# Selective-scan context mixer, ternary MLP, masked attention and routed experts

A Trainium2 kernel in raw Bass, and a series of changes to it. Each change is traced through the code, then its result is given.

The kernel projects context tokens to keys and values, runs a gated selective scan, and adds a ternary-weight MLP, masked attention and a top-8 expert stage to the residual `xres`. Each engine has its own instruction stream, and named semaphores order every exchange between streams. `run_steps` staggers pipeline stages over tiles, straight for the first and the draining steps and in a `Fori` loop for any between. The 32 key and value groups are computed by `kv` on `pe` and copied out of PSUM by `act` (groups 0 to 9 and 20 to 31) or `dve` (10 to 19), and `wait_kv` turns a group number into counts of `kv_act` and `kv_dve`. SBUF regions and the eight PSUM banks are reused between phases.

## The inputs

The reference program's inputs, by name, type and shape:

~~~text
x: float32 [4, 256, 256]
ctx_1024: float32 [4, 256, 128]
mask_BxS2_bf1: bool [4, 256]
g_xattn: float32 [2]
g_ffn: float32 [2]
L0_xattn_in_proj_w: float32 [256, 128]
L0_xattn_conv_w: float32 [256, 1, 4]
L0_xattn_conv_b: float32 [256]
L0_xattn_x_proj_w: float32 [40, 256]
L0_xattn_dt_proj_w: float32 [256, 8]
L0_xattn_dt_proj_b: float32 [256]
L0_xattn_A_log: float32 [256, 16]
L0_xattn_D: float32 [256]
L0_ffn_c_fc: float32 [256, 1024]
L0_ffn_c_proj: float32 [256, 1024]
L1_xattn_Wq: float32 [256, 2048]
L1_xattn_Wk: float32 [128, 1024]
L1_xattn_Wv: float32 [128, 1024]
L1_xattn_Wo: float32 [2048, 256]
L1_ffn_gate_w: float32 [64, 256]
L1_ffn_w_gate: float32 [64, 256, 128]
L1_ffn_w_up: float32 [64, 256, 128]
L1_ffn_w_down: float32 [64, 128, 256]
~~~

## The kernel

This version passes the check below. Parts that the changes do not touch are left out, as marked.

~~~python
from contextlib import ExitStack
import concourse.bass as bass
from concourse import mybir
F32 = mybir.dt.float32
BF16 = mybir.dt.bfloat16
U32 = mybir.dt.uint32
U8 = mybir.dt.uint8
ALU = mybir.AluOpType
ACT = mybir.ActivationFunctionType
AX = mybir.AxisListType
P = 128
NB, L, DM = 4, 256, 256
NT = NB * L // P
T = NB * L
DC = 128
ND = 2
NST, NTAP, RANK = 16, 4, 8
NPROJ = RANK + 2 * NST
HID = 1024
NH, NKV, HD = 16, 8, 128
NE, TOPK, CAP, FE = 64, 8, 128, 128
REC = DM + 2 * TOPK + 1
EPS = 1e-5
ROUND = 12582912.0
SLOTW = 3 * DM
NSLOT = 32
PRE = 10
WCOLS = NSLOT * SLOTW
KVCOL = WCOLS - 2 * NKV * T
def wait(eng, sem, value):
    if isinstance(value, int) and value <= 0:
        return
    eng.wait_ge(sem, value)
def run_steps(eng, count, unroll, stages, cuts=(), first=None):
    depth = max(lag for lag, _ in stages)
    def straight(steps):
        for s in steps:
            for lag, fn in stages:
                t = s - lag
                if 0 <= t < count:
                    fn(t, t % unroll, t // unroll, t)
    up = lambda n: -(-n // unroll) * unroll
    at = 0
    for end in (*cuts, count):
        head = min(first if first is not None else at + up(depth + (unroll if at == 0 else 0)), end)
        straight(range(at, head))
        if head < end:
            with eng.Fori(0, (end - head) // unroll) as i:
                for base in range(head, end, 1)[:unroll]:
                    for lag, fn in stages:
                        r = (base - lag) % unroll
                        fn(i * unroll + (base - lag), r, i + (base - lag - r) // unroll, base - lag)
        at = end
    straight(range(count, count + depth))
# ... lines 55 to 57 left out
):
    stack = ExitStack()
    with stack:
        sem = lambda name: stack.enter_context(nc.semaphore(name))
        sbuf = lambda name, shape, dt=F32: stack.enter_context(nc.sbuf_tensor(name, shape, dt))
        NREC = NE * CAP
        xg_dram = nc.dram_tensor("dispatched", [NREC + T * TOPK, REC], F32, kind="Internal").ap()
        yk_dram = nc.dram_tensor("expert_out", [T * TOPK + NREC, DM], F32, kind="Internal").ap()
# ... lines 66 to 82 left out
        NTMP = 23000
        NTAIL = 2700
# ... lines 85 to 87 left out
            def take(cols, dt=F32, parts=P):
                n = cols if dt in (F32, U32) else (cols + 1) // 2 if dt == BF16 else (cols + 3) // 4
                a = at[0]
                at[0] += n
                assert at[0] <= size, (at[0], size)
                v = area[0:parts, a:a + n]
                return v if dt == F32 else v.bitcast(dt)
# ... lines 95 to 159 left out
        tail = carver(tmp[:, NTMP - NTAIL:NTMP], NTAIL)
        xT = v2(tail(ND * T), ND)
        xn3 = v2(tail(2 * DM), 2)
        st3, mv3, rs3 = tail(16), tail(8), tail(4)
        ab = carver(tmp, NTMP - NTAIL)
        vbuf = ab(2 * 2 * HD).rearrange("p (m s d) -> p m s d", m=2, s=2)
        Pn = ab(2 * 512).rearrange("p (r a s) -> p r a s", r=2, a=2)
        qTh = ab(2 * 2 * L).rearrange("p (m u t) -> p m u t", m=2, u=2)
        sm = ab(2 * 512).rearrange("p (r a s) -> p r a s", r=2, a=2)
        pe_ = ab(2 * 512).rearrange("p (r a s) -> p r a s", r=2, a=2)
        pT = ab(2 * 512).rearrange("p (r a s) -> p r a s", r=2, a=2)
        attT = ab(4 * L).rearrange("p (m u t) -> p m u t", m=2, u=2)
        wq_sb = ab(2 * ND * 2 * HD).rearrange("p (m c d) -> p m c d", m=2, c=ND)
        wo_sb = v2(ab(NH * DM), NH)
        mx, nm, sume, rc = v2(ab(4), 2), v2(ab(4), 2), v2(ab(4), 2), v2(ab(4), 2)
        mask_sb = ab(NB * L, U8)
        maskb = v2(ab(NB * L), NB)
        mask_now = ab(L)
        valid = ab(NB)
        rec = v2(ab(2 * REC), 2)
        xTr = v2(ab(DM), ND)
        rp = v2(ab(2 * NE), 2)
        oh = v2(ab(2 * TOPK * NE), 2)
        ohp = ab(TOPK * NE)
        fl = v2(ab(2 * NE), 2)
        cum = ab(NE)
        idxu = v2(ab(2 * TOPK, U32), 2)
        posk = ab(TOPK)
# ... lines 188 to 196 left out
        sil = v2(ra(2 * FE), 2)
        hh = v2(ra(2 * FE), 2)
        hT = v2(ra(2 * CAP), 2)
        ysb = v2(ra(8 * DM), 8)
        wsl = v2(ra(8), 8)
        msc = v2(ra(8 * 2), 8)
        junk = v2(ra(2 * 16), 2)
        row = v2(ra(8, U32), 8)
        yall = v2(weights[:, 0:4 * TOPK * DM], 4)
        ysum = v2(ra(2 * DM), 2)
        initrec = sbuf("initrec", [P, REC])
        zeros = sbuf("zeros", [P, 1024])
        ps = stack.enter_context(nc.psum_tensor("ps", [P, 8 * 512], F32))
        bank = lambda k, n=1: ps[:, 512 * k:512 * (k + n)]
        ld_ctx, ld_small, ld_x, ld_kv = sem("ld_ctx"), sem("ld_small"), sem("ld_x"), sem("ld_kv")
        ld_vec = sem("ld_vec")
        ld_gates, ld_mask, ld_mlp = sem("ld_gates"), sem("ld_mask"), sem("ld_mlp")
        ld_wo, ld_preA, ld_preB = sem("ld_wo"), sem("ld_preA"), sem("ld_preB")
        init_done = sem("init_done")
        consts, sel_done = sem("consts"), sem("sel_done")
        tanh_done = sem("tanh_done")
        ctxT_ps, smallT_ps, ctxT_sb, smallT_sb = sem("ctxT_ps"), sem("smallT_ps"), sem("ctxT_sb"), sem("smallT_sb")
        xin_ps, upad_sb, conv_done, u_sb = sem("xin_ps"), sem("upad_sb"), sem("conv_done"), sem("u_sb")
        xdbl_ps, xdbl_sb, split_done, stacked = sem("xdbl_ps"), sem("xdbl_sb"), sem("split_done"), sem("stacked")
        dt_ps, dt_done = sem("dt_ps"), sem("dt_done")
# ... lines 222 to 263 left out
        yk_ld = [sem(f"yk_ld{r}") for r in range(4)]
        ysum_done, out_done, stored = sem("ysum_done"), sem("out_done"), sem("stored")
        block = stack.enter_context(nc.Block())
        NCONST = 18
        NKVG = 2 * NKV * T // 512
        KV_DVE = range(10, 20)
        def wait_kv(eng, g):
            by_dve = sum(i in KV_DVE for i in range(g + 1))
            wait(eng, kv_dve, by_dve)
            wait(eng, kv_act, g + 1 - by_dve)
        def kv_place(g):
            n, h = (g % 16) // 2, g % 2
            at = 2 + g % 2 if g < 20 else 2 - g % 2 if g < 26 else 1
            return (kT if g < 16 else vS)[:, n, 512 * h:512 * h + 512], bank(at)
        NU = 2 * NKV
        run_units = lambda eng, stages: run_steps(eng, NB * NU, NU, stages, first=NU)
        def tile_at(step, h, fn):
            return step - h, lambda t, r, q, low: fn(h, q, 2 * q + h) if r == h else None
        @block.sync
        def _(sp):
            sp.dma_start(ctxn, ctx_tokens.rearrange("b (h p) c -> p (b h) c", p=P)).then_inc(ld_ctx, 16)
            sp.dma_start(in_n, in_proj_w.rearrange("(e p) c -> p e c", p=P)).then_inc(ld_ctx, 16)
            sp.dma_start(xres[:, :, :], x.rearrange("b (h p) d -> p (b h) d", p=P)).then_inc(ld_x, 16)
            sp.dma_start(xp_n[0:NPROJ, :], x_proj_w).then_inc(ld_small, 16)
            sp.dma_start(dtp_n, dt_proj_w.rearrange("(e p) r -> p e r", p=P)).then_inc(ld_small, 16)
# ... lines 289 to 296 left out
            sp.dma_start(xg_dram[0:NREC, :].rearrange("(e c) f -> c e f", c=CAP),
                         initrec[:, :].unsqueeze(1).to_broadcast([P, NE, REC])).then_inc(init_done, 16)
            ykz = yk_dram[0:T * TOPK, :].rearrange("(p i r) d -> p i (r d)", p=P, r=4)
            sp.dma_start(ykz, zeros[:, :].unsqueeze(1).to_broadcast([P, T * TOPK // P // 4, 4 * DM])
                         ).then_inc(init_done, 16)
            sp.wait_ge(ctxT_ps, 2)
            sp.wait_ge(dt_ps, 4)
            sp.wait_ge(split_done, 3)
            sp.wait_ge(conv_done, 2)
            for w, src in enumerate((c_fc, c_proj)):
                sp.dma_start(v2(wraw[:, w], ND), src.rearrange("(c p) h -> p c h", p=P)).then_inc(ld_mlp, 16)
            def load_experts(e, slot, signal):
                dst = weights[:, bass.ds(slot * SLOTW, 2 * SLOTW)]
                gu = dst[:, 0:4 * DM].rearrange("p (w g f) -> p w g f", g=2, f=FE)
                for g, w in enumerate((w_gate, w_up)):
                    sp.dma_start(gu[:, :, g, :], w[bass.ds(e, 2)].rearrange("a (c p) f -> p (a c) f", p=P)
                                 ).then_inc(signal, 16)
                sp.dma_start(v2(dst[:, 4 * DM:], 2), w_down[bass.ds(e, 2)].rearrange("a p f -> p a f")
                             ).then_inc(signal, 16)
            wq_cols = Wq.rearrange("(c p) n -> p c n", p=P)
            def load_wq(t, r, q, low):
                if r % 2:
                    return
                j = r // 2
                if low >= 4:
                    sp.wait_ge(q_ps, NKV * q + j - 1)
                sp.dma_start(wq_sb[:, j % 2], wq_cols[:, :, 2 * j * HD:(2 * j + 2) * HD]).then_inc(ld_wq[j % 2], 16)
            sp.wait_ge(x1_done, NB)
            for e in range(0, PRE, 2):
                load_experts(e, e, ld_preA)
            sp.wait_ge(x2_done, NT)
            sp.dma_start(mask_sb, mask.rearrange("b s -> (b s)").partition_broadcast(P)).then_inc(ld_mask, 16)
            sp.dma_start(wo_sb, Wo.rearrange("(h d) n -> d h n", d=HD)).then_inc(ld_wo, 16)
            run_units(sp, [(0, load_wq)])
            sp.wait_ge(x3_done, NB * NKV)
            for e in range(PRE, NSLOT, 2):
                load_experts(e, e, ld_preB)
            sp.wait_ge(init_done, 32)
            sp.wait_ge(dispatched, 16 * NT * TOPK)
            def load_xg(t, r, q, low):
                if r % 2:
                    return
                if low >= 8:
                    sp.wait_ge(xgT_ps, t - 6)
# ... lines 341 to 366 left out
        def _(pool):
            def unit(out_ap, step):
                return pool.affine_select(out=out_ap, in_=out_ap, compare_op=ALU.not_equal, fill=1.0, base=0,
                                          pattern=[[-1, P]], channel_multiplier=1)
            pool.dma_start(cw, conv_w.rearrange("(e p) a k -> p e (a k)", p=P)).then_inc(ld_vec, 16)
            pool.dma_start(cb, conv_b.rearrange("(e p) -> p e", p=P), allow_slow_non_contiguous=True).then_inc(ld_vec, 16)
            pool.dma_start(dtb, dt_proj_b.rearrange("(e p) -> p e", p=P), allow_slow_non_contiguous=True).then_inc(ld_vec, 16)
            pool.dma_start(dsk, D_skip.rearrange("(e p) -> p e", p=P), allow_slow_non_contiguous=True).then_inc(ld_vec, 16)
            pool.dma_start(alog, A_log.rearrange("(e p) n -> p e n", p=P)).then_inc(ld_vec, 16)
            pool.dma_start(gates[:, 0:2], g_xattn.partition_broadcast(P)).then_inc(ld_gates, 16)
            pool.dma_start(gates[:, 2:4], g_ffn.partition_broadcast(P)).then_inc(ld_gates, 16)
            pool.memset(ident[:, :], 0.0).then_inc(consts, 1)
            pool.memset(identb[:, :], 0.0).then_inc(consts, 1)
            pool.wait_ge(consts, 2)
            unit(ident[:, :], 1).then_inc(consts, 1)
            unit(identb[:, :], 1).then_inc(consts, 1)
            pool.memset(upad[:, :, :, 0:NTAP - 1], 0.0).then_inc(consts, 1)
            pool.memset(nhalf[:, :], -0.5).then_inc(consts, 1)
# ... lines 385 to 398 left out
            for e in range(ND):
                pool.memset(dA[:, e].rearrange("p (b l) -> p b l", b=NB)[:, :, 0:1], 0.0).then_inc(sel_done, 1)
            pool.memset(ones[:, :], 1.0).then_inc(consts, 1)
            pool.memset(tri[:, :], 1.0).then_inc(consts, 1)
# ... lines 403 to 410 left out
            pool.iota(empty_row[:, :], [[CAP, NE]], base=T * TOPK + 1, channel_multiplier=1, **io).then_inc(consts, 1)
            pool.memset(initrec[:, 0:DM], 0.0).then_inc(consts, 1)
            pool.memset(initrec[:, DM:DM + TOPK], -1.0).then_inc(consts, 1)
            pool.memset(initrec[:, DM + TOPK:REC - 1], 0.0).then_inc(consts, 1)
            pool.memset(initrec[:, REC - 1:REC], -1.0).then_inc(consts, 1)
            pool.memset(zeros[:, :], 0.0).then_inc(pool_chain, 1)
            pool.wait_ge(pool_chain, 6)
            def prods(t, r, q, low):
# ... lines 419 to 426 left out
            def rstd(src, dst, stats, tmp_count, signal, t):
                pool.wait_ge(stats, t + 1)
                pool.tensor_scalar(dst, src, EPS, None, ALU.add).then_inc(pool_chain, 1)
                tmp_count[0] += 1
                pool.wait_ge(pool_chain, tmp_count[0])
                pool.tensor_tensor(dst, dst, nhalf[:, 0:1], ALU.pow).then_inc(signal, 1)
            chain = [6]
            def rstd2(t, *_):
                r = t % 2
                wait(pool, xn_done, t - 1)
                rstd(mvf[:, 2 * r + 1:2 * r + 2], rsf[:, r:r + 1], st_done, chain, rstd_done, t)
            def square(t, *_):
                pool.wait_ge(relu_done, t + 1)
                wait(pool, qf_done, t - 1)
                pool.tensor_tensor(sq[:, t % 2], rl[:, t % 2], rl[:, t % 2], ALU.mult).then_inc(sq_done, 1)
            def rstd3(t, *_):
                r = t % 2
                wait(pool, xn3_done, t - 1)
                rstd(mv3[:, 2 * r + 1:2 * r + 2], rs3[:, r:r + 1], st3_done, chain, rstd3_done, t)
# ... lines 446 to 453 left out
            def rstd4(h, q, k):
                pool.wait_ge(st4_done, k + 1)
                pool.sem_inc(scatter_go, 1)
                pool.tensor_scalar(rmv[:, h, 2:3], rmv[:, h, 1:2], EPS, None, ALU.add).then_inc(rstd4_sum, 1)
                pool.wait_ge(rstd4_sum, k + 1)
                pool.tensor_tensor(rmv[:, h, 2:3], rmv[:, h, 2:3], nhalf[:, 0:1], ALU.pow).then_inc(rstd4_done, 1)
# ... lines 460 to 472 left out
            pool.wait_ge(x2_done, NT)
            pool.wait_ge(init_done, 32)
            pool.sem_inc(rec_free, 1)
            run_units(pool, [(1, vcopy), tile_at(20, 0, rstd4), tile_at(21, 1, rstd4),
# ... lines 477 to 487 left out
        def _(act):
# ... lines 489 to 491 left out
            act.wait_ge(ld_vec, 16 * 5)
            act.activation(aexp, alog, ACT.Exp).then_inc(a_exp, 1)
            for n in range(2):
                act.wait_ge(ctxT_ps, n + 1)
                act.activation(ctxT[:, 512 * n:512 * n + 512], bank(n), ACT.Copy).then_inc(ctxT_sb, 1)
            act.wait_ge(consts, 5)
            for g in range(4):
                e, h = g // 2, g % 2
                act.wait_ge(xin_ps, g + 1)
                act.activation(upad[:, e, 2 * h:2 * h + 2, NTAP - 1:], v2(bank(4 + g), 2), ACT.Copy).then_inc(upad_sb, 1)
            def kv_evac(*groups):
                for g in groups:
                    act.wait_ge(kv_ps, g + 1)
                    dst, src = kv_place(g)
                    act.activation(dst, src, ACT.Copy).then_inc(kv_act, 1)
            def gate(*tiles):
                for t in tiles:
                    act.activation(zs[:, t], xres[:, t, :], ACT.Silu, bias=nb1[:, t:t + 1],
                                   scale=rs1[:, t:t + 1]).then_inc(zs_done, 1)
# ... lines 511 to 520 left out
            for h in range(2):
                act.wait_ge(xdbl_ps, h + 1)
                act.activation(xdbl[0:NPROJ, 512 * h:512 * h + 512], bank(h)[0:NPROJ, :],
                               ACT.Copy).then_inc(xdbl_sb, 1)
            gate(*range(2, NT))
            for e in range(ND):
# ... lines 527 to 529 left out
            for e in range(ND):
                act.wait_ge(act_sp, 4)
                act.activation(sp_z[:, e], sp_z[:, e], ACT.Exp, scale=-1.0).then_inc(act_sp, 1)
            for e in range(ND):
                act.wait_ge(act_sp, 6)
# ... lines 535 to 538 left out
            def da(t, r, q, low):
                for e in range(ND):
                    m = 2 * t + e
                    wait(act, scan_done, m - 1 if low > 0 or e > 0 else 0)
                    if low == 0:
                        act.wait_ge(dt_done, e + 1)
# ... lines 545 to 547 left out
            def ccopy(t, r, q, low):
                act.wait_ge(c_rdy, t + 1)
                wait(act, prod_done, 2 * t - 2 if low > 1 else 0)
                act.activation(csb[:, r], bank(2, 2), ACT.Copy).then_inc(c_sb, 1)
            run_steps(act, NST, 2, [(0, da), (0, ccopy)])
            act.wait_ge(ld_mlp, 32)
            wait_kv(act, 15)
            for w in range(2):
                act.activation(wneg, wraw[:, w], ACT.Abs, accum_out=wsc[:, w:w + 1]).then_inc(wabs_done, 1)
                act.wait_ge(wabs_done, w + 1)
            act.wait_ge(scale_done, 1)
            for w in (1, 0):
                act.activation(wraw[:, w], wraw[:, w], ACT.Identity, bias=wsc[:, 8:9], scale=wsc[:, 4 + w:5 + w]
                               ).then_inc(wround_done, 1)
            kv_evac(20, 21, 22, 23, 24, 25)
            act.preload_act_table(ACT.Exp)
            for g in range(4):
                act.wait_ge(w2T_ps, g + 1)
                act.activation(w2T[:, 2 * g:2 * g + 2, :].rearrange("p a d -> p (a d)"),
                               bank(6).bitcast(BF16)[:, 0:512], ACT.Copy).then_inc(w2T_sb, 1)
            def x_high(t, *_):
                act.wait_ge(xT_ps, t + 1)
                wait(act, h_ps, t - 1)
                act.activation(xhi[:, t % 2].rearrange("p c t -> p (c t)"), bank(0)[:, 0:DM], ACT.Copy).then_inc(hi_done, 1)
            def x_middle(t, *_):
                act.wait_ge(r1_done, t + 1)
                act.activation(xmid[:, t % 2].rearrange("p c t -> p (c t)"), xr1[:, t % 2], ACT.Copy).then_inc(mid_done, 1)
            def relu(t, *_):
                r = t % 2
                act.wait_ge(h_ps, t + 1)
                wait(act, rs_done, t - 1)
                wait(act, sq_done, t - 1)
                act.activation(rl[:, r], bank(2 + 2 * r, 2), ACT.Relu).then_inc(relu_done, 1)
            def quantise(t, *_):
                r = t % 2
                act.wait_ge(rs_done, t + 1)
                act.wait_ge(sq_done, t + 1)
                wait(act, qb_done, t - 1)
                act.activation(qf[:, r], sq[:, r], ACT.Identity, bias=wsc[:, 8:9],
                               scale=sml[:, 8 * (t % 4) + 3:8 * (t % 4) + 4]).then_inc(qf_done, 1)
            def qT_evac(t, *_):
                act.wait_ge(qT_ps, t + 1)
                wait(act, o_ps, t - 1)
                act.activation(qT[:, t % 2].rearrange("p h t -> p (h t)"), bank(6).bitcast(BF16), ACT.Copy).then_inc(qT_sb, 1)
            def xT3_evac(t, *_):
                act.wait_ge(xT3_ps, t + 1)
                act.activation(xT[:, :, t * P:(t + 1) * P], v2(bank(1)[:, 0:DM], ND), ACT.Copy).then_inc(xT3_sb, 1)
            def last_values(t, *_):
                if t < NKVG - 26:
                    kv_evac(26 + t)
            run_steps(act, NT, NT, [(2, relu), (3, quantise), (6, xT3_evac), (0, x_high), (4, qT_evac), (0, x_middle),
                                    (0, last_values)])
            def q_evac(t, r, q, low):
# ... lines 601 to 604 left out
                if low >= 4:
                    act.wait_ge(s_ps, t - 2)
                act.activation(qTh[:, j % 2].rearrange("p u t -> p (u t)"), bank(6), ACT.Copy).then_inc(q_sb, 1)
            def exps(t, r, q, low):
                r2 = r % 2
# ... lines 610 to 623 left out
            def pv_evac(t, r, q, low):
                j, uu = r // 2, r % 2
                act.wait_ge(pv_ps, t + 1)
                if low >= 4:
                    act.wait_ge(ao_ps, NKV * q + j - 1)
                act.activation(attT[:, j % 2, uu], bank(4)[:, uu * L:(uu + 1) * L], ACT.Copy).then_inc(att_sb, 1)
            def rT_evac(h, q, k):
                act.wait_ge(rT_ps, k + 1)
                if h == 1:
                    act.wait_ge(lg_ps, k)
                act.activation(xTr.rearrange("p c t -> p (c t)"), bank(5)[:, 0:DM], ACT.Copy).then_inc(rT_sb, 1)
            def rexp(h, q, k):
                act.wait_ge(rmax_done, k + 1)
                act.activation(rp[:, h], bank(5)[:, DM:DM + NE], ACT.Exp, bias=rsm[:, h, 0:1],
                               accum_out=rsm[:, h, 1:2]).then_inc(rexp_done, 1)
# ... lines 639 to 641 left out
            def xgT_evac(t, r, q, low):
                act.wait_ge(xgT_ps, t + 1)
                if low >= 2:
                    act.wait_ge(gu_ps, t - 1)
                act.activation(xgT[:, r % 2].rearrange("p c t -> p (c t)"), bank(r % 2)[:, 0:DM], ACT.Copy
                               ).then_inc(xgT_sb, 1)
            def silu(t, r, q, low):
                act.wait_ge(gu_ps, t + 1)
                if low >= 2:
                    act.wait_ge(h_done, t - 1)
                act.activation(sil[:, r % 2], bank(2 + r % 2)[:, 0:FE], ACT.Silu).then_inc(sil_done, 1)
            def hT_evac(t, r, q, low):
                act.wait_ge(hT_ps, t + 1)
                if low >= 2:
                    act.wait_ge(yd_ps, t - 1)
                act.activation(hT[:, r % 2], bank(4 + r % 2)[:, 0:CAP], ACT.Copy).then_inc(hT_sb, 1)
            act.preload_act_table(ACT.Silu)
            run_steps(act, NE, 8, [(0, xgT_evac), (1, silu), (2, hT_evac)])
        @block.tensor
        def _(pe):
# ... lines 662 to 682 left out
            for g in range(4):
                e, h = g // 2, g % 2
                mm(bank(4 + g), inT[:, e * P:(e + 1) * P], ctxT[:, 512 * h:512 * h + 512], True, True).then_inc(xin_ps, 1)
            def kv(g):
                if g == 0:
                    pe.wait_ge(ld_kv, 32)
                if g < 2:
                    pe.wait_ge(smallT_sb, 2)
                else:
                    wait_kv(pe, g - 2 if g < 26 else g - 1)
                n, h = (g % 16) // 2, g % 2
                if g < 16:
                    a, b = wk_sb[:, n * HD:(n + 1) * HD], ctxT[:, 512 * h:512 * h + 512]
                else:
                    a, b = ctxT[:, n * P:(n + 1) * P], wv_sb[:, 512 * h:512 * h + 512]
                mm(kv_place(g)[1], a, b, True, True).then_inc(kv_ps, 1)
            for g in range(10):
                kv(g)
# ... lines 701 to 737 left out
                def fn(t, r, q, low):
                    pe.wait_ge(prod_done, 2 * t + e + 1)
                    for h in range(2):
                        ins = mm(bank(4 + 2 * e + h), ident[:, :], prod[:, e, 512 * h:512 * h + 512], False,
                                 low == NST - 1, skip_group_check=True)
                    ins.then_inc(prod_used, 1)
# ... lines 744 to 746 left out
            pe.wait_ge(c_sb, NST)
            mm(bank(3)[:, 0:2], ones[:, :], wsc[:, 0:2], True, True).then_inc(wsum_ps, 1)
            pe.wait_ge(dbu_done, 2 * NST)
            for g in range(20, 23):
                kv(g)
            pe.wait_ge(yz_done, 2)
            pe.wait_ge(scale_done, 1)
            wait_kv(pe, 22)
            for b in range(NB):
                for h in range(2):
                    for e in range(ND):
                        ins = pe.transpose(bank(b)[:, h * DM + e * P:h * DM + (e + 1) * P],
                                           dtu[:, e, b * L + h * P:b * L + (h + 1) * P], ident[:, :])
                ins.then_inc(yT_ps, 1)
            pe.wait_ge(x1_done, NB)
            for g in range(23, 26):
                kv(g)
            pe.wait_ge(w2_done, 1)
            for g in range(4):
                wait(pe, w2T_sb, g)
                for n in range(2):
                    for c in range(ND):
                        h = 2 * g + n
                        ins = pe.transpose(bank(6).bitcast(BF16)[:, n * DM + c * P:n * DM + (c + 1) * P],
                                           w2q[:, c, h * P:(h + 1) * P], identb[:, :])
                ins.then_inc(w2T_ps, 1)
            pe.wait_ge(w1_done, 1)
            pe.wait_ge(w2T_sb, 4)
            def x_turn(t, *_):
                pe.wait_ge(xn_done, t + 1)
                wait(pe, r1_done, t)
                for c in range(ND):
                    ins = pe.transpose(bank(0)[:, c * P:(c + 1) * P], xn[:, t % 2, c * P:(c + 1) * P], ident[:, :])
                ins.then_inc(xT_ps, 1)
            def hidden(t, *_):
                r = t % 2
                pe.wait_ge(lo_done, t + 1)
                wait(pe, relu_done, t - 1)
                for h in range(2):
                    n = 0
# ... lines 787 to 792 left out
            def q_turn(t, *_):
                pe.wait_ge(qb_done, t + 1)
                wait(pe, qT_sb, t)
                for h in range(HID // P):
                    ins = pe.transpose(bank(6).bitcast(BF16)[:, h * P:(h + 1) * P], qb[:, t % 2, h * P:(h + 1) * P],
                                       identb[:, :])
                ins.then_inc(qT_ps, 1)
            def mlp_out(t, *_):
                pe.wait_ge(qT_sb, t + 1)
                wait(pe, x2_done, t)
                for h in range(HID // P):
                    ins = mm(bank(7)[:, 0:DM], qT[:, t % 2, h], w2T[:, h], h == 0, h == HID // P - 1)
                ins.then_inc(o_ps, 1)
            def x3_turn(t, *_):
                if t == 0:
                    wait_kv(pe, NKVG - 1)
                pe.wait_ge(xn3_done, t + 1)
                wait(pe, xT3_sb, t)
                for c in range(ND):
                    ins = pe.transpose(bank(1)[:, c * P:(c + 1) * P], xn3[:, t % 2, c * P:(c + 1) * P], ident[:, :])
                ins.then_inc(xT3_ps, 1)
            def last_values(t, *_):
                if t < NKVG - 26:
                    kv(26 + t)
# ... lines 817 to 851 left out
                if low >= 1:
                    pe.wait_ge(att_sb, t)
                for c in range(2):
                    ins = mm(bank(4)[:, uu * L:(uu + 1) * L], vbuf[:, j % 2, c], pT[:, r % 2, c], c == 0, c == 1)
                ins.then_inc(pv_ps, 1)
            def att_out(t, r, q, low):
                if r % 2 == 0:
                    return
                j = r // 2
                pe.wait_ge(att_sb, t + 1)
                if low >= 2:
                    pe.wait_ge(x3_done, NKV * q + j)
                for a in range(2):
                    for uu in range(2):
                        ins = mm(bank(7)[:, a * DM:(a + 1) * DM], attT[:, j % 2, uu, a * P:(a + 1) * P],
                                 wo_sb[:, 2 * j + uu], uu == 0, uu == 1)
                ins.then_inc(ao_ps, 1)
            def r_turn(h, q, k):
                pe.wait_ge(rec_done, k + 1)
                if h == 1:
                    pe.wait_ge(rexp_done, k)
                for c in range(ND):
                    ins = pe.transpose(bank(5)[:, c * P:(c + 1) * P], rec[:, h, c * P:(c + 1) * P], ident[:, :])
                ins.then_inc(rT_ps, 1)
            def logits(h, q, k):
                pe.wait_ge(rT_sb, k + 1)
                for c in range(ND):
                    ins = mm(bank(5)[:, DM:DM + NE], xTr[:, c], gateT[:, c], c == 0, c == 1)
                ins.then_inc(lg_ps, 1)
            def positions(h, q, k):
                pe.wait_ge(fl_done, k + 1)
                pe.wait_ge(cum_done, k + 1)
                if h == 0:
                    pe.wait_ge(rexp_done, k + 2)
                else:
                    pe.wait_ge(pos_used, k)
                mm(bank(5)[:, DM + NE:DM + 2 * NE], tri[:, :], fl[:, h], True, False)
                mm(bank(5)[:, DM + NE:DM + 2 * NE], ones[:, :], cum, False, True).then_inc(pos_ps, 1)
            pe.wait_ge(xT3_sb, NT)
            pe.wait_ge(ld_wo, 16)
            run_units(pe, [(2, scores), (3, p_turn), (0, q_proj), (4, att_out),
                           tile_at(22, 0, r_turn), tile_at(23, 0, logits), tile_at(24, 1, r_turn),
                           tile_at(25, 1, logits), tile_at(26, 0, positions), tile_at(28, 1, positions), (3, pv)])
            def xg_turn(t, r, q, low):
                pe.wait_ge(xg_ld[r // 2], 16 * (q + 1))
                if low >= 2:
                    pe.wait_ge(xgT_sb, t - 1)
                for c in range(ND):
                    ins = pe.transpose(bank(r % 2)[:, c * P:(c + 1) * P], xg[:, r, c * P:(c + 1) * P], ident[:, :])
                ins.then_inc(xgT_ps, 1)
            def pair_at(t, r, low):
                return (t - r % 2 - (NSLOT if low >= NSLOT else 0)) * SLOTW
# ... lines 904 to 914 left out
            def h_turn(t, r, q, low):
                pe.wait_ge(h_done, t + 1)
                if low >= 2:
                    pe.wait_ge(hT_sb, t - 1)
                pe.transpose(bank(4 + r % 2)[:, 0:CAP], hh[:, r % 2], ident[:, :]).then_inc(hT_ps, 1)
            def down(t, r, q, low):
                pe.wait_ge(hT_sb, t + 1)
                if low >= 2:
                    pe.wait_ge(ysb_done, t - 1)
                mm(bank(6 + r % 2)[:, 0:DM], hT[:, r % 2],
                   weights[:, bass.ds(pair_at(t, r, low) + 4 * DM + r % 2 * DM, DM)], True, True).then_inc(yd_ps, 1)
            pe.wait_ge(pos_used, NT)
            pe.wait_ge(ld_preA, 24 * PRE)
# ... lines 928 to 930 left out
        def _(dve):
            chain = [0]
            def link(ins):
                chain[0] += 1
                ins.then_inc(dve_chain, 1)
                dve.wait_ge(dve_chain, chain[0])
# ... lines 937 to 983 left out
            dve.tensor_tensor(bc_lo[n, :], xdbl_r[n, :], bc_mid[n, :], ALU.subtract).then_inc(split_done, 1)
            def kv_evac(*groups):
                for g in groups:
                    dve.wait_ge(kv_ps, g + 1)
                    dst, src = kv_place(g)
                    dve.tensor_copy(dst, src).then_inc(kv_dve, 1)
# ... lines 990 to 1005 left out
            def dbu(t, r, q, low):
                dve.wait_ge(b_rdy, t + 1)
                for e in range(ND):
                    wait(dve, scan_done, 2 * t + e - 1 if low > 0 else 0)
                    dve.tensor_tensor(dBu[:, e], dtu[:, e], bank(0, 2), ALU.mult).then_inc(dbu_done, 1)
            def scan(t, r, q, low):
                for e in range(ND):
                    dve.wait_ge(dbu_done, 2 * t + e + 1)
                    dve.wait_ge(da_rdy, 2 * t + e + 1)
                    wait(dve, prod_done, 2 * t + e - 1 if low > 0 else 0)
                    dve.tensor_tensor_scan(hst[:, e], dA[:, e], dBu[:, e], 0.0, ALU.mult, ALU.add).then_inc(scan_done, 1)
            run_steps(dve, NST, 2, [(0, dbu), (0, scan)])
# ... lines 1018 to 1025 left out
            link(dve.tensor_scalar(wsc[:, 7:8], wsc[:, 10:11], 1.0 / 255.0, None, ALU.mult))
            def ternary(w, dst, turn, signal):
                dve.wait_ge(wround_done, turn)
                link(dve.tensor_scalar(wraw[:, w], wraw[:, w], ROUND + 1, ROUND - 1, ALU.min, ALU.max))
                dve.tensor_scalar(dst.rearrange("p c h -> p (c h)"), wraw[:, w], -ROUND, None, ALU.add
                                  ).then_inc(signal, 1)
            dve.wait_ge(zs_done, NT)
            for e in range(ND):
                dve.wait_ge(prod_used, 2 * NST - 1 + e)
                dve.tensor_tensor(v2(dtu[:, e], NB), v2(bank(4 + 2 * e, 2), NB), zs[:, e:NT:2, :], ALU.mult
                                  ).then_inc(yz_done, 1)
            ternary(1, w2q, 1, w2_done)
            for b in range(NB):
                dve.wait_ge(yT_ps, b + 1)
                xv = xres[:, 2 * b:2 * b + 2, :].rearrange("p a d -> p (a d)")
                dve.scalar_tensor_tensor(out=xv, in0=bank(b), scalar=tg[:, 0:1], in1=xv, op0=ALU.mult,
                                         op1=ALU.add).then_inc(x1_done, 1)
            ternary(0, w1q, 2, w1_done)
            dve.wait_ge(w1_done, 1)
            marks = {}
            def mark(name, ins):
                chain[0] += 1
                ins.then_inc(dve_chain, 1)
                marks[name] = chain[0]
            after = lambda name: dve.wait_ge(dve_chain, marks[name])
            v = lambda t, k: sml[:, 8 * (t % 4) + k:8 * (t % 4) + k + 1]
            def stats2(t, *_):
                mark("stats2", dve.bn_stats(stf[:, 8 * (t % 2):8 * (t % 2) + 6], xres[:, t, :]))
            def aggr2(t, *_):
                after("stats2")
                wait(dve, xn_done, t - 1)
                dve.bn_aggr(mvf[:, 2 * (t % 2):2 * (t % 2) + 2], stf[:, 8 * (t % 2):8 * (t % 2) + 6]).then_inc(st_done, 1)
            def norm2(t, *_):
                r = t % 2
                dve.wait_ge(rstd_done, t + 1)
                wait(dve, xT_ps, t - 1)
                dve.tensor_scalar(xn[:, r], xres[:, t, :], mvf[:, 2 * r:2 * r + 1], rsf[:, r:r + 1], ALU.subtract,
                                  ALU.mult).then_inc(xn_done, 1)
            def x_rest(t, *_):
                dve.wait_ge(hi_done, t + 1)
                wait(dve, mid_done, t - 1)
                dve.tensor_tensor(xr1[:, t % 2], bank(0)[:, 0:DM], xhi[:, t % 2].rearrange("p c t -> p (c t)"),
                                  ALU.subtract).then_inc(r1_done, 1)
            def x_low(t, *_):
                dve.wait_ge(mid_done, t + 1)
                wait(dve, h_ps, t - 1)
                dve.tensor_tensor(xlo[:, t % 2].rearrange("p c t -> p (c t)"), xr1[:, t % 2],
                                  xmid[:, t % 2].rearrange("p c t -> p (c t)"), ALU.subtract).then_inc(lo_done, 1)
            def row_max(t, *_):
                dve.wait_ge(relu_done, t + 1)
                wait(dve, qf_done, t - 3)
                wait(dve, x2_done, t - 3)
                mark("max", dve.tensor_reduce(v(t, 0), rl[:, t % 2], AX.X, ALU.max))
            def row_square(t, *_):
                after("max")
                mark("square", dve.tensor_tensor(v(t, 1), v(t, 0), v(t, 0), ALU.mult))
            def row_xmax(t, *_):
                after("square")
                mark("xmax", dve.tensor_scalar(v(t, 1), v(t, 1), wsc[:, 9:10], EPS, ALU.mult, ALU.max))
            def row_recip(t, *_):
                after("xmax")
                mark("recip", dve.reciprocal(v(t, 2), v(t, 1)))
            def row_scales(t, *_):
                after("recip")
                dve.tensor_scalar(v(t, 4), v(t, 1), wsc[:, 7:8], None, ALU.mult)
                dve.tensor_scalar(v(t, 3), v(t, 2), wsc[:, 6:7], None, ALU.mult).then_inc(rs_done, 1)
            def q_bf16(t, *_):
                dve.wait_ge(qf_done, t + 1)
                wait(dve, qT_ps, t - 1)
                dve.tensor_scalar(qb[:, t % 2], qf[:, t % 2], -ROUND, None, ALU.add).then_inc(qb_done, 1)
            def x2(t, *_):
                dve.wait_ge(o_ps, t + 1)
                dve.scalar_tensor_tensor(out=xres[:, t, :], in0=bank(7)[:, 0:DM], scalar=v(t, 4), in1=xres[:, t, :],
                                         op0=ALU.mult, op1=ALU.add).then_inc(x2_done, 1)
            def stats3(t, *_):
                dve.wait_ge(x2_done, t + 1)
                mark("stats3", dve.bn_stats(st3[:, 8 * (t % 2):8 * (t % 2) + 6], xres[:, t, :]))
            def aggr3(t, *_):
                after("stats3")
                dve.bn_aggr(mv3[:, 2 * (t % 2):2 * (t % 2) + 2], st3[:, 8 * (t % 2):8 * (t % 2) + 6]).then_inc(st3_done, 1)
            def norm3(t, *_):
                r = t % 2
                dve.wait_ge(rstd3_done, t + 1)
                wait(dve, xT3_ps, t - 1)
                dve.tensor_scalar(xn3[:, r], xres[:, t, :], mv3[:, 2 * r:2 * r + 1], rs3[:, r:r + 1],
                                  ALU.subtract, ALU.mult).then_inc(xn3_done, 1)
            run_steps(dve, NT, NT, [(0, stats2), (3, row_recip), (0, aggr2), (1, x_low), (3, row_scales), (4, q_bf16),
                                    (5, x2), (6, norm3), (0, norm2), (2, row_max), (5, stats3), (0, x_rest),
                                    (2, row_square), (5, aggr3), (2, row_xmax)])
            dve.wait_ge(ld_mask, 16)
            link(dve.tensor_scalar(maskb.rearrange("p b s -> p (b s)"), mask_sb, -1.0, 1e30, ALU.add, ALU.mult))
            link(dve.tensor_reduce(valid, maskb, AX.X, ALU.max))
# ... lines 1118 to 1136 left out
            def pT_evac(t, r, q, low):
                dve.wait_ge(pT_ps, t + 1)
                if low >= 2:
                    dve.wait_ge(pv_ps, t - 1)
                dve.tensor_copy(pT[:, r % 2].rearrange("p a s -> p (a s)"), bank(2 + r % 2)).then_inc(pT_sb, 1)
# ... lines 1142 to 1159 left out
            LINKS = 24
            links = [0]
            def rlink(q, ins):
                links[0] += 1
                ins.then_inc(route_chain, 1)
                dve.wait_ge(route_chain, LINKS * q + links[0])
# ... lines 1166 to 1175 left out
            def norm4(h, q, k):
                dve.wait_ge(rstd4_done, k + 1)
                dve.tensor_copy(rec[:, h, REC - 1:REC], tok8[:, bass.ds(k, 1)])
                dve.tensor_scalar(rec[:, h, 0:DM], xk(k), rmv[:, h, 0:1], rmv[:, h, 2:3], ALU.subtract, ALU.mult
                                  ).then_inc(rec_done, 1)
            def rmax(h, q, k):
                dve.wait_ge(lg_ps, k + 1)
                dve.tensor_reduce(rsm[:, h, 0:1], bank(5)[:, DM:DM + NE], AX.X, ALU.max, negate=True
                                  ).then_inc(rmax_done, 1)
# ... lines 1185 to 1194 left out
            def one_hot(h, q, k):
                top_i = rec[:, h, DM:DM + TOPK]
                rlink(q, dve.tensor_tensor(v2(oh[:, h], TOPK), iota_e[:, :].unsqueeze(1).to_broadcast([P, TOPK, NE]),
                                           top_i.unsqueeze(2).to_broadcast([P, TOPK, NE]), ALU.is_equal))
                dve.tensor_reduce(fl[:, h], oh[:, h].rearrange("p (k e) -> p e k", k=TOPK), AX.X, ALU.add
                                  ).then_inc(fl_done, 1)
# ... lines 1201 to 1245 left out
            def gated(t, r, q, low):
                dve.wait_ge(sil_done, t + 1)
                if low >= 2:
                    dve.wait_ge(hT_ps, t - 1)
                dve.tensor_tensor(hh[:, r % 2], sil[:, r % 2], bank(2 + r % 2)[:, FE:2 * FE], ALU.mult
                                  ).then_inc(h_done, 1)
            def weigh(t, r, q, low):
                dve.wait_ge(yd_ps, t + 1)
                dve.wait_ge(row_done, t + 1)
                dve.tensor_scalar(ysb[:, r], bank(6 + r % 2)[:, 0:DM], wsl[:, r], None, ALU.mult).then_inc(ysb_done, 1)
# ... lines 1256 to 1263 left out
_INS = ['x', 'ctx_1024', 'mask_BxS2_bf1', 'g_xattn', 'g_ffn', 'L0_xattn_in_proj_w', 'L0_xattn_conv_w',
# ... lines 1265 to 1267 left out
def kernel(**inputs):
# ... lines 1269 to 1274 left out
    for name in _INS:
        a = _np.ascontiguousarray(inputs[name])
        arrays[f"in_{name}"] = a
        args.append(nc.dram_tensor(f"in_{name}", a.shape, _mybir.dt.from_np(a.dtype), kind="ExternalInput").ap())
    args.append(nc.dram_tensor("out_0", (NB, L, DM), F32, kind="ExternalOutput").ap())
# ... lines 1280 to 1283 left out
~~~

## The check

Each version is built for the chip and then run in the instruction-level simulator with its race detector on. The run must end, and the outputs must be finite and agree with the reference within bounds. A version can fail by a data race (a PSUM bank conflict among them), a semaphore race, a deadlock, NaN or inf, wrong values, a read of memory that it has not written, or a refusal by the build. The simulator fills memory that was never written with NaN and refuses most reads of bytes that still belong to an earlier tile.

## Change 1, to the kernel above

~~~diff
--- before.py
+++ after.py
@@ -559,8 +559,8 @@
             for w in (1, 0):
                 act.activation(wraw[:, w], wraw[:, w], ACT.Identity, bias=wsc[:, 8:9], scale=wsc[:, 4 + w:5 + w]
                                ).then_inc(wround_done, 1)
-            kv_evac(20, 21, 22, 23, 24, 25)
-            act.preload_act_table(ACT.Exp)
+                if w == 1:
+                    kv_evac(20, 21, 22)
             for g in range(4):
                 act.wait_ge(w2T_ps, g + 1)
                 act.activation(w2T[:, 2 * g:2 * g + 2, :].rearrange("p a d -> p (a d)"),
~~~

The change has `act` run `kv_evac` for groups 20 to 22 between the two `wround_done` activations, and removes its evacuation of groups 23 to 25 and the `Exp` table preload. Two things are to be checked: whether `kv(20)` to `kv(22)` can complete before the second `wround_done` increment, and whether `kv_act` reaches every count that `wait_kv` demands of `pe` from `kv(25)` on.

`KV_DVE = range(10, 20)` leaves groups 0 to 9 and 20 upward to `act`, so `kv_act` stands at 10 before group 20. `kv(20)` and `kv(21)` ask for 10, and `kv(22)`, through `wait_kv(pe, 20)`, for 11. All three stand before `pe.wait_ge(yz_done, 2)` and wait for no `wround_done`. `act` copies group 20 after its first `wround_done` increment; that gives 11 and releases `kv(22)`. The copies end at 13 and the second `wround_done` follows, so the first place holds.

`pe` passes `wait_kv(pe, 22)` with 13, then `x1_done`. `kv(23)` and `kv(24)` ask for 12 and 13. `kv(25)` calls `wait_kv(pe, 23)`: 24 groups less 10 by `dve` is 14. The fourteenth increment is the copy of group 23, which the diff removes.

`act` has moved on to its wait for `w2T_ps` of 1. `pe` raises `w2T_ps` only behind `kv(25)`. So `pe` waits for a `kv_act` increment from `act`, and `act` for a transpose from `pe`. Neither can move. The removed `Exp` preload carries no increment and has no part in this.

Verdict: it deadlocks.

Result: the version deadlocked.

~~~text
DeadlockException: Deadlock detected!
simulate(): machine quiescent with 60 timeline(s) still parked — deadlock:
  core 0 I-1295: parked on SemWait { wait: SyncWait { sync_type: semaphore, id: 159, ant_name: Some("w2T_ps"), wait_mode: sem_ge_imm, wait_value: Some(1), wait_reg: None }, receive_overhead_ns: 8 }
  core 0 I-1297: parked on DeviceAcquire { device: Engine { engine: Activation, component: WAIT_STAGE }, role: OTHER, parts: DeviceParts { mask: 65535, mode: 0 } }
  core 0 I-1299: parked on DeviceAcquire { device: Engine { engine: Activation, component: WAIT_STAGE }, role: OTHER, parts: DeviceParts { mask: 65535, mode: 0 } }
  core 0 I-1301: parked on DeviceAcquire { device: Engine { engine: Activation, component: WAIT_STAGE }, role: OTHER, parts: DeviceParts { mask: 65535, mode: 0 } }
[cut]
~~~

## Change 2, to the kernel above

~~~diff
--- before.py
+++ after.py
@@ -314,7 +314,7 @@
                 sp.dma_start(v2(dst[:, 4 * DM:], 2), w_down[bass.ds(e, 2)].rearrange("a p f -> p a f")
                              ).then_inc(signal, 16)
             wq_cols = Wq.rearrange("(c p) n -> p c n", p=P)
-            def load_wq(t, r, q, low):
+            def load_wq(t, r, q, low, loaded=True):
                 if r % 2:
                     return
                 j = r // 2
@@ -559,12 +559,13 @@
             for w in (1, 0):
                 act.activation(wraw[:, w], wraw[:, w], ACT.Identity, bias=wsc[:, 8:9], scale=wsc[:, 4 + w:5 + w]
                                ).then_inc(wround_done, 1)
-            kv_evac(20, 21, 22, 23, 24, 25)
-            act.preload_act_table(ACT.Exp)
+                if w == 1:
+                    kv_evac(20, 21, 22)
             for g in range(4):
                 act.wait_ge(w2T_ps, g + 1)
                 act.activation(w2T[:, 2 * g:2 * g + 2, :].rearrange("p a d -> p (a d)"),
-                               bank(6).bitcast(BF16)[:, 0:512], ACT.Copy).then_inc(w2T_sb, 1)
+                               bank(6 + g % 2).bitcast(BF16)[:, 0:512], ACT.Copy).then_inc(w2T_sb, 1)
+            kv_evac(23, 24, 25)
             def x_high(t, *_):
                 act.wait_ge(xT_ps, t + 1)
                 wait(act, h_ps, t - 1)
@@ -758,18 +759,18 @@
                         ins = pe.transpose(bank(b)[:, h * DM + e * P:h * DM + (e + 1) * P],
                                            dtu[:, e, b * L + h * P:b * L + (h + 1) * P], ident[:, :])
                 ins.then_inc(yT_ps, 1)
+            pe.wait_ge(w2_done, 1)
+            for g in range(4):
+                wait(pe, w2T_sb, g - 1)
+                for n in range(2):
+                    for c in range(ND):
+                        h = 2 * g + n
+                        ins = pe.transpose(bank(6 + g % 2).bitcast(BF16)[:, n * DM + c * P:n * DM + (c + 1) * P],
+                                           w2q[:, c, h * P:(h + 1) * P], identb[:, :])
+                ins.then_inc(w2T_ps, 1)
             pe.wait_ge(x1_done, NB)
             for g in range(23, 26):
                 kv(g)
-            pe.wait_ge(w2_done, 1)
-            for g in range(4):
-                wait(pe, w2T_sb, g)
-                for n in range(2):
-                    for c in range(ND):
-                        h = 2 * g + n
-                        ins = pe.transpose(bank(6).bitcast(BF16)[:, n * DM + c * P:n * DM + (c + 1) * P],
-                                           w2q[:, c, h * P:(h + 1) * P], identb[:, :])
-                ins.then_inc(w2T_ps, 1)
             pe.wait_ge(w1_done, 1)
             pe.wait_ge(w2T_sb, 4)
             def x_turn(t, *_):
@@ -1035,13 +1036,13 @@
                 dve.tensor_tensor(v2(dtu[:, e], NB), v2(bank(4 + 2 * e, 2), NB), zs[:, e:NT:2, :], ALU.mult
                                   ).then_inc(yz_done, 1)
             ternary(1, w2q, 1, w2_done)
+            ternary(0, w1q, 2, w1_done)
             for b in range(NB):
                 dve.wait_ge(yT_ps, b + 1)
                 xv = xres[:, 2 * b:2 * b + 2, :].rearrange("p a d -> p (a d)")
                 dve.scalar_tensor_tensor(out=xv, in0=bank(b), scalar=tg[:, 0:1], in1=xv, op0=ALU.mult,
                                          op1=ALU.add).then_inc(x1_done, 1)
-            ternary(0, w1q, 2, w1_done)
-            dve.wait_ge(w1_done, 1)
+            dve.wait_ge(x1_done, NB)
             marks = {}
             def mark(name, ins):
                 chain[0] += 1
~~~

The change moves the `w2T` transposes ahead of the `x1_done` wait, alternates them between banks 6 and 7, splits `act`'s `kv_evac`, and runs `ternary(0, ...)` before the `x1` updates. Two things are to be checked: whether the `w2T_sb` wait of `g - 1` keeps each bank's earlier transposes until `act` has copied them, and whether the reordered waits of `pe`, `act` and `dve` form no cycle.

Transposes 0 and 2 write bank 6, and 1 and 3 write bank 7. `wait` returns at once for values up to 0, so groups 0 and 1 are not held. Both banks are free by then: `dve` read them for `dtu`, and `pe.wait_ge(yz_done, 2)` stands earlier. Group 2 waits for `w2T_sb` 1, the copy of group 0; group 3 waits for 2, the copy of group 1. `act` reads the same `bank(6 + g % 2)`, and `pe.wait_ge(w2T_sb, 4)` guards later use. Each bank is kept until copied.

Copies 20 to 22 need only `kv(20)` to `kv(22)`, which `pe` issues before waiting for `yz_done`. They lift `kv_act` to 13, as `wait_kv(pe, 22)` asks. The second `wround_done` follows, so `dve` finishes both `ternary` calls and takes the four `yT_ps` counts into `x1_done`.

All four `w2T_ps` increments precede `kv(23)`, so `act` reaches `kv_evac(23, 24, 25)`. `kv(25)` needs `kv_act` 14, the copy of group 23, already issued by `pe`. `dve.wait_ge(x1_done, NB)` waits for `dve`'s own four increments. Every wait rests on work issued earlier, so there is no cycle.

Verdict: it passes the check.

Result: the version passed the check.

## Change 3, on top of change 2

~~~diff
--- before.py
+++ after.py
@@ -169,10 +169,8 @@
         pe_ = ab(2 * 512).rearrange("p (r a s) -> p r a s", r=2, a=2)
         pT = ab(2 * 512).rearrange("p (r a s) -> p r a s", r=2, a=2)
         attT = ab(4 * L).rearrange("p (m u t) -> p m u t", m=2, u=2)
-        wq_sb = ab(2 * ND * 2 * HD).rearrange("p (m c d) -> p m c d", m=2, c=ND)
         wo_sb = v2(ab(NH * DM), NH)
         mx, nm, sume, rc = v2(ab(4), 2), v2(ab(4), 2), v2(ab(4), 2), v2(ab(4), 2)
-        mask_sb = ab(NB * L, U8)
         maskb = v2(ab(NB * L), NB)
         mask_now = ab(L)
         valid = ab(NB)
@@ -206,6 +204,8 @@
         ysum = v2(ra(2 * DM), 2)
         initrec = sbuf("initrec", [P, REC])
         zeros = sbuf("zeros", [P, 1024])
+        wq_sb = zeros[:, :].rearrange("p (m c d) -> p m c d", m=2, c=ND)
+        mask_sb = initrec[:, 0:NB * L // 4].bitcast(U8)
         ps = stack.enter_context(nc.psum_tensor("ps", [P, 8 * 512], F32))
         bank = lambda k, n=1: ps[:, 512 * k:512 * (k + n)]
         ld_ctx, ld_small, ld_x, ld_kv = sem("ld_ctx"), sem("ld_small"), sem("ld_x"), sem("ld_kv")
@@ -273,7 +273,7 @@
             wait(eng, kv_act, g + 1 - by_dve)
         def kv_place(g):
             n, h = (g % 16) // 2, g % 2
-            at = 2 + g % 2 if g < 20 else 2 - g % 2 if g < 26 else 1
+            at = 2 + g % 2 if g < 20 else 2 - g % 2 if g < 23 else 4 + g % 2 if g < 26 else 1
             return (kT if g < 16 else vS)[:, n, 512 * h:512 * h + 512], bank(at)
         NU = 2 * NKV
         run_units = lambda eng, stages: run_steps(eng, NB * NU, NU, stages, first=NU)
@@ -320,6 +320,8 @@
                 j = r // 2
                 if low >= 4:
                     sp.wait_ge(q_ps, NKV * q + j - 1)
+                elif loaded:
+                    return
                 sp.dma_start(wq_sb[:, j % 2], wq_cols[:, :, 2 * j * HD:(2 * j + 2) * HD]).then_inc(ld_wq[j % 2], 16)
             sp.wait_ge(x1_done, NB)
             for e in range(0, PRE, 2):
@@ -768,9 +770,9 @@
                         ins = pe.transpose(bank(6 + g % 2).bitcast(BF16)[:, n * DM + c * P:n * DM + (c + 1) * P],
                                            w2q[:, c, h * P:(h + 1) * P], identb[:, :])
                 ins.then_inc(w2T_ps, 1)
-            pe.wait_ge(x1_done, NB)
             for g in range(23, 26):
                 kv(g)
+            pe.wait_ge(x1_done, NB)
             pe.wait_ge(w1_done, 1)
             pe.wait_ge(w2T_sb, 4)
             def x_turn(t, *_):
@@ -862,6 +864,8 @@
                 pe.wait_ge(att_sb, t + 1)
                 if low >= 2:
                     pe.wait_ge(x3_done, NKV * q + j)
+                else:
+                    pe.wait_ge(ld_wo, 16)
                 for a in range(2):
                     for uu in range(2):
                         ins = mm(bank(7)[:, a * DM:(a + 1) * DM], attT[:, j % 2, uu, a * P:(a + 1) * P],
@@ -889,7 +893,6 @@
                 mm(bank(5)[:, DM + NE:DM + 2 * NE], tri[:, :], fl[:, h], True, False)
                 mm(bank(5)[:, DM + NE:DM + 2 * NE], ones[:, :], cum, False, True).then_inc(pos_ps, 1)
             pe.wait_ge(xT3_sb, NT)
-            pe.wait_ge(ld_wo, 16)
             run_units(pe, [(2, scores), (3, p_turn), (0, q_proj), (4, att_out),
                            tile_at(22, 0, r_turn), tile_at(23, 0, logits), tile_at(24, 1, r_turn),
                            tile_at(25, 1, logits), tile_at(26, 0, positions), tile_at(28, 1, positions), (3, pv)])
~~~

The change places `wq_sb` in `zeros` and `mask_sb` in `initrec`, moves groups 23 to 25 to banks 4 and 5, shifts two `pe` waits, and makes `load_wq` return early for `low < 4`. Two things are to be checked: whether the `mask_sb` load starts only after the initialising DMAs have read `initrec`, and whether both halves of `wq_sb` receive their first load and `ld_wq` increment.

The mask load follows `sp.wait_ge(x2_done, NT)`, with no `init_done` wait of `sp` between the initialising stores and it. `sp` issues the store from `initrec` and after it the two `ld_mlp` loads, each with 128 rows outermost on either side, so all spread over the same sixteen engine queues. `act` waits for `ld_mlp` 32 before the work that leads to `x2_done`, so those later loads are complete on every engine when the mask load is issued. The Trainium skill's page "DMA: Bandwidth & Descriptors" states that within one engine's queue descriptors start in order, and that an earlier one has finished reading when a later one completes. The store only reads `initrec`, so the first place holds.

`run_units(sp, [(0, load_wq)])` passes four arguments, so `loaded` stays `True`. Step 0 (`j` 0) and step 2 (`j` 1) have `low` below 4 and return before `sp.dma_start`. Step 4 has `j` 2 and waits for `q_ps` of 0 + 2 - 1 = 1. Both `ld_wq` counts are still 0.

`ld_wq` signals that a half has arrived; `q_ps` counts projections made from the halves. The first projection reads half 0 and so needs its load, which would bring `ld_wq[0]` to 16; the next load needs `q_ps` 1, and `q_ps` 1 needs the first projection. The circle is closed.

Verdict: it deadlocks.

Result: the version deadlocked.

~~~text
DeadlockException: Deadlock detected!
simulate(): machine quiescent with 47 timeline(s) still parked — deadlock:
  core 0 I-1454: parked on SemWait { wait: SyncWait { sync_type: semaphore, id: 185, ant_name: Some("q_ps"), wait_mode: sem_ge_imm, wait_value: Some(1), wait_reg: None }, receive_overhead_ns: 8 }
  core 0 I-1456: parked on DeviceAcquire { device: Engine { engine: Activation, component: WAIT_STAGE }, role: OTHER, parts: DeviceParts { mask: 65535, mode: 0 } }
  core 0 I-1457: parked on DeviceAcquire { device: Engine { engine: Activation, component: WAIT_STAGE }, role: OTHER, parts: DeviceParts { mask: 65535, mode: 0 } }
  core 0 I-1459: parked on DeviceAcquire { device: Engine { engine: Activation, component: WAIT_STAGE }, role: OTHER, parts: DeviceParts { mask: 65535, mode: 0 } }
[cut]
~~~

## Change 4, on top of change 2

~~~diff
--- before.py
+++ after.py
@@ -169,10 +169,8 @@
         pe_ = ab(2 * 512).rearrange("p (r a s) -> p r a s", r=2, a=2)
         pT = ab(2 * 512).rearrange("p (r a s) -> p r a s", r=2, a=2)
         attT = ab(4 * L).rearrange("p (m u t) -> p m u t", m=2, u=2)
-        wq_sb = ab(2 * ND * 2 * HD).rearrange("p (m c d) -> p m c d", m=2, c=ND)
         wo_sb = v2(ab(NH * DM), NH)
         mx, nm, sume, rc = v2(ab(4), 2), v2(ab(4), 2), v2(ab(4), 2), v2(ab(4), 2)
-        mask_sb = ab(NB * L, U8)
         maskb = v2(ab(NB * L), NB)
         mask_now = ab(L)
         valid = ab(NB)
@@ -206,6 +204,8 @@
         ysum = v2(ra(2 * DM), 2)
         initrec = sbuf("initrec", [P, REC])
         zeros = sbuf("zeros", [P, 1024])
+        wq_sb = zeros[:, :].rearrange("p (m c d) -> p m c d", m=2, c=ND)
+        mask_sb = initrec[:, 0:NB * L // 4].bitcast(U8)
         ps = stack.enter_context(nc.psum_tensor("ps", [P, 8 * 512], F32))
         bank = lambda k, n=1: ps[:, 512 * k:512 * (k + n)]
         ld_ctx, ld_small, ld_x, ld_kv = sem("ld_ctx"), sem("ld_small"), sem("ld_x"), sem("ld_kv")
@@ -273,7 +273,7 @@
             wait(eng, kv_act, g + 1 - by_dve)
         def kv_place(g):
             n, h = (g % 16) // 2, g % 2
-            at = 2 + g % 2 if g < 20 else 2 - g % 2 if g < 26 else 1
+            at = 2 + g % 2 if g < 20 else 2 - g % 2 if g < 23 else 4 + g % 2 if g < 26 else 1
             return (kT if g < 16 else vS)[:, n, 512 * h:512 * h + 512], bank(at)
         NU = 2 * NKV
         run_units = lambda eng, stages: run_steps(eng, NB * NU, NU, stages, first=NU)
@@ -320,12 +320,17 @@
                 j = r // 2
                 if low >= 4:
                     sp.wait_ge(q_ps, NKV * q + j - 1)
+                elif loaded:
+                    return
                 sp.dma_start(wq_sb[:, j % 2], wq_cols[:, :, 2 * j * HD:(2 * j + 2) * HD]).then_inc(ld_wq[j % 2], 16)
             sp.wait_ge(x1_done, NB)
             for e in range(0, PRE, 2):
                 load_experts(e, e, ld_preA)
+            sp.wait_ge(init_done, 32)
+            for t in (0, 2):
+                load_wq(t, t, 0, t, loaded=False)
+            sp.dma_start(mask_sb, mask.rearrange("b s -> (b s)").partition_broadcast(P)).then_inc(ld_mask, 16)
             sp.wait_ge(x2_done, NT)
-            sp.dma_start(mask_sb, mask.rearrange("b s -> (b s)").partition_broadcast(P)).then_inc(ld_mask, 16)
             sp.dma_start(wo_sb, Wo.rearrange("(h d) n -> d h n", d=HD)).then_inc(ld_wo, 16)
             run_units(sp, [(0, load_wq)])
             sp.wait_ge(x3_done, NB * NKV)
@@ -768,9 +773,9 @@
                         ins = pe.transpose(bank(6 + g % 2).bitcast(BF16)[:, n * DM + c * P:n * DM + (c + 1) * P],
                                            w2q[:, c, h * P:(h + 1) * P], identb[:, :])
                 ins.then_inc(w2T_ps, 1)
-            pe.wait_ge(x1_done, NB)
             for g in range(23, 26):
                 kv(g)
+            pe.wait_ge(x1_done, NB)
             pe.wait_ge(w1_done, 1)
             pe.wait_ge(w2T_sb, 4)
             def x_turn(t, *_):
@@ -862,6 +867,8 @@
                 pe.wait_ge(att_sb, t + 1)
                 if low >= 2:
                     pe.wait_ge(x3_done, NKV * q + j)
+                else:
+                    pe.wait_ge(ld_wo, 16)
                 for a in range(2):
                     for uu in range(2):
                         ins = mm(bank(7)[:, a * DM:(a + 1) * DM], attT[:, j % 2, uu, a * P:(a + 1) * P],
@@ -889,7 +896,6 @@
                 mm(bank(5)[:, DM + NE:DM + 2 * NE], tri[:, :], fl[:, h], True, False)
                 mm(bank(5)[:, DM + NE:DM + 2 * NE], ones[:, :], cum, False, True).then_inc(pos_ps, 1)
             pe.wait_ge(xT3_sb, NT)
-            pe.wait_ge(ld_wo, 16)
             run_units(pe, [(2, scores), (3, p_turn), (0, q_proj), (4, att_out),
                            tile_at(22, 0, r_turn), tile_at(23, 0, logits), tile_at(24, 1, r_turn),
                            tile_at(25, 1, logits), tile_at(26, 0, positions), tile_at(28, 1, positions), (3, pv)])
~~~

The change places `wq_sb` in `zeros` and `mask_sb` in `initrec`, issues their first loads before the `x2_done` wait, moves groups 23 to 25 to banks 4 and 5, and shifts two `pe` waits. Two things are to be checked: whether all reads of `zeros` and `initrec` end before those loads write, and whether banks 4 and 5 are free whenever `kv` or `hidden` writes them.

`initrec` and `zeros` are the sources of the two initialising stores, and each store raises `init_done` by 16. `sp.wait_ge(init_done, 32)` therefore passes only when both are complete, and it stands before the two `load_wq` calls and the mask load. Those calls fill halves 0 and 1, 512 columns each of 1024, and raise each `ld_wq` by 16. The mask's 1024 bytes take 256 of `initrec`'s 273 columns. In `run_units`, steps 0 and 2 return, and step 4 waits for `q_ps` 1 before rewriting half 0. The first place holds.

Groups 23 and 25 use bank 5, and 24 uses bank 4. `dve`'s earlier reads of both end with `yz_done`, which `pe` has awaited. `kv(25)` waits for `kv_act` 14, the copy of group 23. The `x1` updates read banks 0 to 3, so these groups need no `x1_done`.

`hidden` reaches banks 4 and 5 at odd tiles. It waits for `lo_done`, which needs `mid_done` from `act`, whose strict FIFO runs `kv_evac(23, 24, 25)` first. `att_out` starts at `low` 1 and awaits `ld_wo` 16 before reading `wo_sb`.

Verdict: it passes the check.

Result: the version passed the check.

## Change 5, on top of change 4

~~~diff
--- before.py
+++ after.py
@@ -320,17 +320,12 @@
                 j = r // 2
                 if low >= 4:
                     sp.wait_ge(q_ps, NKV * q + j - 1)
-                elif loaded:
-                    return
                 sp.dma_start(wq_sb[:, j % 2], wq_cols[:, :, 2 * j * HD:(2 * j + 2) * HD]).then_inc(ld_wq[j % 2], 16)
             sp.wait_ge(x1_done, NB)
             for e in range(0, PRE, 2):
                 load_experts(e, e, ld_preA)
-            sp.wait_ge(init_done, 32)
-            for t in (0, 2):
-                load_wq(t, t, 0, t, loaded=False)
+            sp.wait_ge(x2_done, NT)
             sp.dma_start(mask_sb, mask.rearrange("b s -> (b s)").partition_broadcast(P)).then_inc(ld_mask, 16)
-            sp.wait_ge(x2_done, NT)
             sp.dma_start(wo_sb, Wo.rearrange("(h d) n -> d h n", d=HD)).then_inc(ld_wo, 16)
             run_units(sp, [(0, load_wq)])
             sp.wait_ge(x3_done, NB * NKV)
~~~

The change drops the early `load_wq` calls and the `init_done` wait before them, lets `load_wq` issue every load inside `run_units`, and moves the `mask_sb` load after the `x2_done` wait. Two things are to be checked: whether each half of `wq_sb` is loaded exactly once per use, and whether the initialising DMAs have finished reading `zeros` and `initrec` before the new loads write there.

`run_units` runs steps 0 to 15 straight and 16 to 63 as three `Fori` trips of 16, each step once. Odd steps return, so 32 loads are issued, 16 for each half, each raising its own `ld_wq[j % 2]` by 16. That is one load for each of 8 column pairs in 4 batches. Steps 0 and 2 fill the two halves unheld. Load number 8q + j otherwise waits for `q_ps` of 8q + j - 1, so the projection two earlier, the last user of that half, is done. Each half is loaded once per use.

`sp` issues the stores from `zeros` and `initrec` and after them the two `ld_mlp` loads. Every side of these has 128 as its slowest dimension, so each transfer uses all sixteen engines. The Trainium skill's page "DMA: Bandwidth & Descriptors" states that descriptors in one engine's queue start in order, and that when a later one completes an earlier one has finished reading.

`act` waits for `ld_mlp` 32 before the copies that lead to `x2_done`, so `sp.wait_ge(x2_done, NT)` passes only when the `ld_mlp` loads are complete on every engine. The stores ahead of them have then finished reading these buffers, and the mask and `wq_sb` loads are issued after that wait. The overwrite follows the read without an `init_done` wait.

Verdict: it passes the check.

Result: the version passed the check.

## Change 6, on top of change 4

~~~diff
--- before.py
+++ after.py
@@ -569,8 +569,7 @@
             for g in range(4):
                 act.wait_ge(w2T_ps, g + 1)
                 act.activation(w2T[:, 2 * g:2 * g + 2, :].rearrange("p a d -> p (a d)"),
-                               bank(6 + g % 2).bitcast(BF16)[:, 0:512], ACT.Copy).then_inc(w2T_sb, 1)
-            kv_evac(23, 24, 25)
+                               bank(6).bitcast(BF16)[:, 0:512], ACT.Copy).then_inc(w2T_sb, 1)
             def x_high(t, *_):
                 act.wait_ge(xT_ps, t + 1)
                 wait(act, h_ps, t - 1)
@@ -764,9 +763,12 @@
                         ins = pe.transpose(bank(b)[:, h * DM + e * P:h * DM + (e + 1) * P],
                                            dtu[:, e, b * L + h * P:b * L + (h + 1) * P], ident[:, :])
                 ins.then_inc(yT_ps, 1)
+            pe.wait_ge(x1_done, NB)
+            for g in range(23, 26):
+                kv(g)
             pe.wait_ge(w2_done, 1)
             for g in range(4):
-                wait(pe, w2T_sb, g - 1)
+                wait(pe, w2T_sb, g)
                 for n in range(2):
                     for c in range(ND):
                         h = 2 * g + n
~~~

The change adds an `x1_done` wait and a `kv(23)` to `kv(25)` loop before the `w2T` transposes, makes their `w2T_sb` wait `g`, has `act` read bank 6 alone, and removes `kv_evac(23, 24, 25)`. Two things are to be checked: whether `act` reads the bank each `w2T` transpose writes, and whether `kv_act` reaches the count each `kv` call waits for.

`pe` still writes each `w2T` transpose to `bank(6 + g % 2)`, while `act` now reads `bank(6)` for every `g`. Groups 1 and 3 lie in bank 7, so `act` would copy groups 0 and 2 a second time in their place. That is a fault, but these transposes stand behind the added `kv` loop, which is met first.

`act` copies groups 0 to 9 and then 20 to 22, so `kv_act` reaches 13. `wait_kv(pe, 22)` asks for 13 and passes, and `dve` supplies the four `x1_done` counts from the `yT` blocks. In the added loop `kv(23)` asks for 12 and `kv(24)` for 13. `kv(25)` calls `wait_kv(pe, 23)`, which is 24 groups less the 10 of `dve`, so 14.

The fourteenth increment was the copy of group 23, and `kv_evac(23, 24, 25)` is removed. `act` stands at its wait for `w2T_ps` of 1, which `pe` raises only after the added loop. `pe` needs an increment that `act` no longer makes, and `act` needs a transpose that `pe` cannot reach. Both stop for good.

Verdict: it deadlocks.

Result: the version deadlocked.

~~~text
DeadlockException: Deadlock detected!
simulate(): machine quiescent with 60 timeline(s) still parked — deadlock:
  core 0 I-1296: parked on SemWait { wait: SyncWait { sync_type: semaphore, id: 159, ant_name: Some("w2T_ps"), wait_mode: sem_ge_imm, wait_value: Some(1), wait_reg: None }, receive_overhead_ns: 8 }
  core 0 I-1298: parked on DeviceAcquire { device: Engine { engine: Activation, component: WAIT_STAGE }, role: OTHER, parts: DeviceParts { mask: 65535, mode: 0 } }
  core 0 I-1300: parked on DeviceAcquire { device: Engine { engine: Activation, component: WAIT_STAGE }, role: OTHER, parts: DeviceParts { mask: 65535, mode: 0 } }
  core 0 I-1302: parked on DeviceAcquire { device: Engine { engine: Activation, component: WAIT_STAGE }, role: OTHER, parts: DeviceParts { mask: 65535, mode: 0 } }
[cut]
~~~
